# A change to a kernel

A Trainium2 kernel in raw Bass. Each change is traced through the code before it is run; then its result is given, and at the end why.

## The inputs

From the reference program:

~~~python
kernel_name = 'mk_seq_postln_d2_jaxref_r8_15b184'
~~~

The reference program's inputs, by name, type and shape:

~~~text
L0_attn_x: float32 [4, 1024, 128]
L0_attn_Wqkv: float32 [384, 128]
L0_attn_Wout: float32 [128, 128]
L0_ffn_Wg: float32 [8, 128]
L0_ffn_W1: float32 [8, 256, 128]
L0_ffn_W2: float32 [8, 256, 128]
L0_ffn_W3: float32 [8, 128, 256]
L1_attn_w_qkv: float32 [384, 128]
L1_attn_w_out: float32 [128, 128]
L1_attn_b_out: float32 [128]
L1_ffn_rW1: float32 [128, 256]
L1_ffn_rb1: float32 [256]
L1_ffn_rW2: float32 [256, 4]
L1_ffn_rb2: float32 [4]
L1_ffn_We1: float32 [4, 128, 512]
L1_ffn_be1: float32 [4, 512]
L1_ffn_We2: float32 [4, 512, 128]
L1_ffn_be2: float32 [4, 128]
~~~

## The kernel

This version passes the check below. Parts that the changes do not touch are left out, as marked.

~~~python
from contextlib import ExitStack
import numpy as np
import concourse.bass as bass
from concourse import mybir
ALU = mybir.AluOpType
ACT = mybir.ActivationFunctionType
AXX = mybir.AxisListType.X
F32 = mybir.dt.float32
F32R = mybir.dt.float32r
U32 = mybir.dt.uint32
P = 128
B, T, D, H = 4, 1024, 128, 16
DK = D // H
NTOK = B * T
CH = 512
TPC = CH // P
# ... lines 17 to 20 left out
G = H // HG
NG = B * G
SLOT = 32
# ... lines 24 to 41 left out
class Causal:
# ... lines 43 to 45 left out
    def __init__(self, sem):
# ... lines 47 to 67 left out
        last = {(qc, kt): (kt == self.last_kt[qc], kt) for qc, kt in ends}
        self.blocks_at = [sorted((b for b in ends if ends[b] == n), key=lambda b: (b[0], last[b]))
# ... lines 70 to 105 left out
class Full:
# ... lines 107 to 110 left out
    def __init__(self, sem):
        self.n = 1
        self.steps = [(qc, kt, qc * CH, CH, kt == KT - 1) for qc in range(CPB) for kt in range(KT)]
        self.S = len(self.steps)
        assert self.S % NP == 0 and self.S * PAIRS_STEP == PAIRS
        self.last = [s for s, x in enumerate(self.steps) if x[4]]
        self.E = HG * self.S
        self.gap = HG * (self.last[0] + 1)
# ... lines 119 to 147 left out
    def pairs_at(self, s, nxt):
# ... lines 149 to 151 left out
        return [(1, first + k) for k in range(PAIRS_STEP)] if nxt else []
class Chain:
    def __init__(self, eng, sem):
        self.eng, self.sem, self.base, self.n = eng, sem, 0, 0
    def at(self, base):
        self.base, self.n = base, 0
    def link(self, ins, apart=None):
        self.n += 1
        ins.then_inc(self.sem, 1)
        self.eng.wait_ge(self.sem, self.base + self.n)
        if apart is not None:
            self.eng.sem_inc(apart, 1)
def build_program(nc, d, out):
    with ExitStack() as ctx:
        def sb(name, shape, dt=F32):
            return ctx.enter_context(nc.sbuf_tensor(name, shape, dt))
        def sem(name):
            return ctx.enter_context(nc.semaphore(name))
        with ExitStack() as overlay:
            bank = [overlay.enter_context(nc.psum_tensor(f"bank{i}", [P, CH], F32)) for i in range(4)]
            pair = [overlay.enter_context(nc.psum_tensor(f"hid_pair{i}", [P, 2, CH], F32)) for i in range(2)]
            hbank = [pair[0][:, 0, :], pair[0][:, 1, :], pair[1][:, 0, :], pair[1][:, 1, :]]
        with ExitStack() as overlay:
            causal_o = [overlay.enter_context(nc.psum_tensor(f"causal_o{h}", [P, CH], F32)) for h in range(CPB)]
            triple = [overlay.enter_context(nc.psum_tensor(f"triple{i}", [P, 3, CH], F32)) for i in range(2)]
        with ExitStack() as overlay:
            sbank = [overlay.enter_context(nc.psum_tensor(f"score{i}", [P, CH], F32)) for i in range(SB)]
            full_o = overlay.enter_context(nc.psum_tensor("full_o", [P, CH], F32))
            ring = [overlay.enter_context(nc.psum_tensor(f"max_pair{i}", [P, 2, CH], F32)) for i in range(2)]
# ... lines 181 to 202 left out
        xt = [sb(f"xt{i}", [P, CH]) for i in range(2)]
        xt2 = xt[1]
# ... lines 205 to 208 left out
        with ExitStack() as overlay:
            rh = overlay.enter_context(nc.sbuf_tensor("rh", [P, 2, CH], F32))
# ... lines 211 to 220 left out
        sc8 = sb("sc8", [P, TPC, 8])
# ... lines 222 to 233 left out
        with ExitStack() as overlay:
            def osb(name, shape, dt=F32):
                return overlay.enter_context(nc.sbuf_tensor(name, shape, dt))
# ... lines 237 to 246 left out
        with ExitStack() as overlay:
            x_hi = [osb(f"x_hi{i}", [P, CH], F32R) for i in range(2)]
# ... lines 249 to 273 left out
        w_loaded = sem("w_loaded")
# ... lines 275 to 287 left out
        class Stage:
            def __init__(self, n):
                self.x_turned = sem(f"st{n}_x_turned")
                self.xt_ready = sem(f"st{n}_xt_ready")
# ... lines 292 to 302 left out
                self.norm = sem(f"st{n}_norm")
# ... lines 304 to 308 left out
                self.o_proj = sem(f"st{n}_o_proj")
# ... lines 310 to 318 left out
                self.x_upper = sem(f"st{n}_x_upper")
# ... lines 320 to 330 left out
                self.chain = sem(f"st{n}_chain")
                self.back_chain = sem(f"st{n}_back_chain")
# ... lines 333 to 347 left out
        stages = [Stage(n) for n in range(3)]
# ... lines 349 to 351 left out
        WEIGHTS = [(w_qkv1, "w_qkv1"), (wg, "wg"), (w3, "w3"), (rw1, "rw1"), (rb1, "rb1"), (rw2, "rw2"),
                   (be1, "be1"), (be2, "be2")]
        ALL_CONSTS = 16 * len(CONSTS)
        ALL_W = 16 * (len(WEIGHTS) + 2)
# ... lines 356 to 361 left out
        def pe_slot_scores(pe, L, i, p, n):
# ... lines 363 to 366 left out
            for bk, j, kt, q0, w, off in L.order_of(n):
                r, rows = slot_rows(j)
                last = nc.tensor.matmul(triple[n % 2][:, bk, off:off + w], k_st[p][rows, kt * P:(kt + 1) * P],
                                        q_st[p][rows, q0:q0 + w], start=True, stop=True, tile_position=(r, 0))
            last.then_inc(L.scores_ready, 1)
        def pe_slot_values(pe, L, i, p, n):
            for k, (qc, kt) in enumerate(L.blocks_at[n]):
                if k == 0:
                    pe.wait_ge(L.clip_done, L.N * i + n + 1)
                if kt == 0:
                    if qc == 0:
                        pe.wait_ge(L.v_staged, i + 1)
                    if not isinstance(i, int) or i > 0:
                        pe.wait_ge(L.o_saved, CPB * (i - 1) + qc + 1)
                for j in range(HG):
                    at, bk, off, c0, w = L.where[qc, kt, j]
                    last = nc.tensor.matmul(causal_o[qc][SLOT * j:SLOT * (j + 1), c0:c0 + w], v_st[p][:, kt, j, :],
                                            cprobs[at % CP][:, bk, off:off + w], start=(kt == 0),
                                            stop=(kt == L.last_kt[qc]), tile_position=(0, SLOT * j))
                last.then_inc(L.pv_done, 1)
        def pe_round(pe, L, i, p, nxt):
            for n in range(L.N):
                to = n + L.LEAD
                if to < L.N:
                    pe_slot_scores(pe, L, i, p, to)
# ... lines 392 to 397 stand in the diff
            pe_round(pe, L, 0, 0, True)
            with pe.Fori(0, NG // 2 - 1) as u:
                pe_round(pe, L, 2 * u + 1, 1, True)
                pe_round(pe, L, 2 * u + 2, 0, True)
            pe_round(pe, L, NG - 1, 1, False)
        def act_slot(act, L, i, n):
            if not isinstance(i, int) or i > 0 or n >= CP:
                act.wait_ge(L.pv_done, L.V * i + L.read_by(n - CP))
            act.wait_ge(L.scores_ready, L.N * i + n + 1)
            nc.scalar.activation(cprobs[n % CP][:, :, :], triple[n % 2][:, :, :], ACT.Exp,
                                 scale=SCALE).then_inc(L.exp_done, 1)
        def act_causal(act, L):
            for n in range(L.N):
                act_slot(act, L, 0, n)
            with act.Fori(1, NG) as i:
                for n in range(L.N):
                    act_slot(act, L, i, n)
        dve_chain = [None]
# ... lines 416 to 419 left out
                edge, plain = None, e
                if kind == "first":
                    edge, plain = e[:, :, 0:P], e[:, :, P:CH]
                    limit = bound[:, 0:1, :].broadcast_to([P, many, P])
                elif kind == "edges":
                    edge, plain = e[:, :, 0:2 * P], e[:, :, 2 * P:CH]
                    limit = bound[:, :, :].rearrange("p x c -> p (x c)")[:, None, :].broadcast_to([P, many, 2 * P])
                elif kind == "twins":
                    halves = e.rearrange("p b (x c) -> p (b x) c", c=2 * P)
                    edge, plain = halves[:, :, 0:P], halves[:, :, P:2 * P]
                    limit = bound[:, 0:1, :].broadcast_to([P, 2 * many, P])
                if edge is not None:
                    nc.vector.scalar_tensor_tensor(edge, edge, float(np.exp(-CLIP)), limit, ALU.max, ALU.min)
                ins = nc.vector.tensor_scalar(plain, plain, float(np.exp(-CLIP)), float(np.exp(CLIP)),
                                              ALU.max, ALU.min)
            ins.then_inc(L.clip_done, 1)
        def dve_save_o(dve, L, i, qc, blocks):
            dve.wait_ge(L.pv_done, blocks)
# ... lines 438 to 450 stand in the diff
            dve.wait_ge(fills, FILLS + 4 * L.n + 2)
            for p in range(2):
                nc.vector.memset(v_st[p][:, :, :, DK:DK + 1], 1.0).then_inc(fills, 1)
        def dve_rcp(dve, st, f):
            dve.wait_ge(st.s_loaded, 16 * (f + 1))
            if not isinstance(f, int) or f > 0:
                dve.wait_ge(st.rcp_kept, 16 * f)
            nc.vector.reciprocal(s_rcp[:, :], s_raw[:, :]).then_inc(st.rcp_done, 1)
        def dve_causal(dve, L):
            dve_round(dve, L, 0, False)
            dve_round(dve, L, 1, True)
# ... lines 462 to 468 stand in the diff
            src = v_all[:, bass.ds(b * KT, KT), bass.ds(g * HG * DK, HG * DK)].rearrange("p t (j c) -> p t j c", c=DK)
            nc.gpsimd.tensor_copy(v_st[p][:, :, :, 0:DK], src).then_inc(L.v_staged, 1)
        def pool_first_values(pool, L):
            pool.wait_ge(fills, FILLS + 4 * (L.n + 1))
            for p in range(2):
                pool_stage_v(pool, L, p, p)
        def pool_causal(pool, L):
            pool.wait_ge(stages[0].v_saved, 2 + CPB)
            pool_first_values(pool, L)
            for i in range(NG - 2):
                pool.wait_ge(L.pv_done, L.values_before(i + 1))
                pool_stage_v(pool, L, i + 2, i % 2)
            pool.wait_ge(L.scores_ready, L.N * NG)
            for p in range(2):
                nc.gpsimd.memset(k_st[p][:, :].bitcast(F32), 1.0).then_inc(layers[1].rows_set, 1)
                nc.gpsimd.memset(q_st[p][:, :].bitcast(F32), 0.0).then_inc(layers[1].rows_set, 1)
            nc.gpsimd.memset(zero_row[:, :], 0.0).then_inc(layers[1].rows_set, 1)
        def sp_load_causal(sp, L, i, p, heads=range(HG)):
# ... lines 487 to 521 left out
        def sp_causal(sp, L):
# ... lines 523 to 536 left out
            for i in range(4, NG - 2):
                next_round(i, i % 2)
                if i == 5:
                    for t, name in WEIGHTS:
                        sp.dma_start(t[tuple(slice(None) for _ in t.shape)], d[name]).then_inc(w_loaded, 16)
                    sp.dma_start(b_o1[:, :], d["b_o1"].broadcast_to([P, D])).then_inc(w_loaded, 16)
                    sp.dma_start(rb2[:, :], d["rb2"].broadcast_to([P, E1])).then_inc(w_loaded, 16)
# ... lines 544 to 549 left out
            sp_load_sums(sp, stages[1], L, 0, 0, 0)
            next_round(NG - 2, 0)
            next_round(NG - 1, 1)
            sp_keep_o(sp, L, NG - 2, 1)
            sp_load_o(sp, stages[1], L, 0, 0, 0)
            sp_load_sums(sp, stages[1], L, 1, 0, 1)
            sp_keep_o(sp, L, NG - 1, 0)
            sp_keep_o(sp, L, NG - 1, 1)
# ... lines 558 to 560 left out
        def pe_pair(pe, L, i, p, m, pos, slot):
# ... lines 562 to 564 left out
            for k, j in enumerate(heads):
                r, rows = slot_rows(j)
                last = nc.tensor.matmul(ring[slot][:, k, :], q_st[p][rows, qt * P:(qt + 1) * P],
                                        k_st[p][rows, half * CH:(half + 1) * CH], start=True, stop=True,
                                        tile_position=(r, 0))
            last.then_inc(L.ring_ready, 1)
# ... lines 571 to 581 left out
        def pe_full_values(pe, L, i, p, s, part):
# ... lines 583 to 590 left out
            for j in range(HG):
                last = nc.tensor.matmul(full_o[SLOT * j:SLOT * (j + 1), cols], v_st[p][:, kt, j, :],
# ... lines 593 to 595 left out
            if part == 1:
                last.then_inc(L.pv_done, 1)
        def pe_full_round(pe, L, i, p, nxt):
            k = 0
            base = L.ring_base(i)
            for s in range(L.S):
                to = s + AHEAD
                ahead = (i, p, to) if to < L.S else (i + 1, 1 - p, to - L.S) if nxt else None
                pairs = L.pairs_at(s, nxt)
# ... lines 605 to 615 left out
                if not nxt:
                    pe_early_front(pe, L, s)
        def first_pairs(L):
            return range(1 + max(m for ms in L.BESIDE_BACK.values() for m in ms), L.FIRST)
        def pe_pair_beside_back(pe, L, n):
            for m in L.BESIDE_BACK.get(n, ()):
# ... lines 622 to 624 left out
        def pe_full(pe, L):
# ... lines 626 to 630 left out
            for i in range(1, NG):
                pe_full_round(pe, L, i, i % 2, i < NG - 1)
# ... lines 633 to 644 left out
        def act_full_round(act, L, i, nxt):
            for s, (qc, kt, q0, w, last_step) in enumerate(L.steps):
# ... lines 647 to 649 left out
                elif nxt:
# ... lines 651 to 653 left out
                if not nxt and s == RH_AT:
                    act_beside(act, stages[2], plan[1].hidden, None, 0, 0, 1)
        def act_full(act, L):
# ... lines 657 to 660 left out
            with act.Fori(0, NG // 2 - 1) as u:
                act_full_round(act, L, 2 * u + 1, True)
                act_full_round(act, L, 2 * u + 2, True)
            act_full_round(act, L, NG - 1, False)
# ... lines 665 to 691 left out
        def dve_full_round(dve, L, i, nxt):
            k = 0
            base = L.ring_base(i)
            for s in range(L.S):
                for up, m in L.pairs_at(s, nxt):
# ... lines 697 to 702 left out
                if nxt and s == L.TURN_0:
                    dve_turn(dve, L, i + 1, 0)
        def dve_pair_beside_back(dve, L, n):
            for m in L.BESIDE_BACK.get(n, ()):
                dve_pair(dve, L, m, m, m % 2)
        def dve_full(dve, L):
# ... lines 709 to 715 left out
            with dve.Fori(0, NG // 2 - 1) as u:
                for k in range(2):
                    dve_full_round(dve, L, 2 * u + 1 + k, True)
            dve_rcp(dve, stages[2], 0)
            dve_full_round(dve, L, NG - 1, False)
        def pool_fill_values(pool, L):
            pool.wait_ge(stages[1].y_done, 2 * B * SPC)
# ... lines 723 to 727 left out
        def pool_full(pool, L):
            pool.wait_ge(stages[1].v_saved, CPB)
            pool_first_values(pool, L)
            pool_cut(pool, L, 0, 0)
            for i in range(NG - 2):
# ... lines 733 to 736 left out
            pool_cut(pool, L, NG - 2, 1)
            pool_cut(pool, L, NG - 1, 0)
            pool_cut(pool, L, NG - 1, 1)
# ... lines 740 to 760 left out
        def sp_full(sp, L):
# ... lines 762 to 767 left out
            with sp.Fori(0, NG // 2 - 1) as u:
# ... lines 769 to 776 left out
            sp_load_sums(sp, stages[2], L, 0, 0, 0)
            sp_keep_o(sp, L, NG - 2, 1)
            sp_load_o(sp, stages[2], L, 0, 0, 0)
            sp_load_aug(sp, L, NG - 1, 1, 1)
            sp_load_sums(sp, stages[2], L, 1, 0, 1)
            sp_keep_o(sp, L, NG - 1, 0)
            sp_keep_o(sp, L, NG - 1, 1)
        def pe_turn_tiles(dst, src):
            for t in range(TPC):
                last = nc.tensor.transpose(dst[:, t * P:(t + 1) * P], src[:, t, :], ident[:, :])
            return last
        def pe_qkv(st, w, x, par):
            for a in range(2):
                nc.tensor.matmul(hbank[2 * par + a], w[:, a, :], x[:, :], start=True, stop=True)
            for t in range(TPC):
                last = nc.tensor.matmul(bank[par][:, t * P:(t + 1) * P], x[:, t * P:(t + 1) * P], w[:, 2, :],
                                        start=True, stop=True)
            last.then_inc(st.qkv_ready, 1)
# ... lines 795 to 801 left out
                        "b h c n -> (b h) c n")
                    sp.dma_start(dst, src[:, :]).then_inc(st.stored, 16)
        STORES = 6 * 16
        def sp_store_pair(sp, st, c, b, hh):
            sp.wait_ge(st.halves_lo, 2 * (c + 1))
            sp.wait_ge(st.halves_hi, 2 * (c + 1))
            for a in range(2):
                for t, half in enumerate((qk_hi, qk_lo)):
                    n = slice(hh * CH, (hh + 1) * CH)
                    dst = q_scr0[b, :, t, n] if a == 0 else k_scr0[b, :, t, :, n]
                    sp.dma_start(dst, half[2 * hh + a][:, :]).then_inc(st.pair_stored[hh], 16)
        PAIR = 4 * 16
        class Beside:
            pass
        plan = [Beside(), Beside()]
        for pl, steps in ((plan[0], (2, 4, 6, 7, 8, 9, 1, 1, 3, 4, None, 5, 7, 9)),
                          (plan[1], (5, 7, None, None, None, None, 1, 1, 3, 6, 8, 11, 13, None))):
            (pl.y_turn, pl.norm2, pl.x2_turn, pl.q, pl.k, pl.v,
# ... lines 820 to 825 stand in the diff
        n_exp = [E0, E1]
        h_banks, h_lead = [2, 4], [1, 3]
        y_bank = [bank[0][:, :], bank[1][:, :]]
        def wait_used(eng, signal, count):
            if not isinstance(count, int) or count > 0:
                eng.wait_ge(signal, count)
        def slice_of(n):
            return slice(n * P, (n + 1) * P)
        def pe_hidden(pe, st, c, par, n, layer):
            pe.wait_ge(st.s_done, c * SPC + n + 1)
            if n == 0:
                pe.wait_ge(st.x_lower, c + 1)
            if layer == 0:
                pe.wait_ge(st.u_done, c * SPC + n + 1)
            for k in range(2 if layer == 0 else 1):
                for a, (w, x) in enumerate(((w_hi[k], x_hi[par]), (w_lo[k], x_hi[par]), (w_hi[k], x_lo[par]))):
                    last = nc.tensor.matmul(hbank[2 * k + n % h_banks[layer]], w[:, slice_of(n)], x[:, :], start=(a == 0),
# ... lines 843 to 850 stand in the diff
        def pe_beside(pe, st, n, back, front, par, layer):
            pl = plan[layer]
            if back is not None:
                if n == pl.y_turn:
                    pe.wait_ge(st.y_saved, back + 2)
                    if layer == 1:
                        pe.wait_ge(st.gate_t, min(back + 2, 2 * B))
                    for t in range(TPC):
                        last = nc.tensor.transpose(bank[3][:, slice_of(t)], y_sb[:, slice_of(t)], ident[:, :])
                    last.then_inc(st.y_turned, 1)
                if n == pl.x2_turn:
                    pe.wait_ge(st.norm2, back + 1)
                    if front is not None:
                        pe.wait_ge(st.gate_pre, front + 1)
                    pe_turn_tiles(bank[2], x_out).then_inc(st.xt2_turned, 1)
                for k, at in enumerate((pl.q, pl.k)):
                    if n == at:
                        pe.wait_ge(st.xt2_ready, back + 1)
                        if k == 1:
                            pe.wait_ge(st.rot_done, 2 * back + 1)
                        for a in range(2):
                            last = nc.tensor.matmul(bank[2 + a][:, :], w_qkv1[:, 2 * k + a, :], xt2[:, :],
                                                    start=True, stop=True)
                        last.then_inc(st.qk_ready, 1)
                if n == pl.v:
                    pe.wait_ge(st.rot_done, 2 * back + 2)
                    for t in range(TPC):
                        last = nc.tensor.matmul(bank[2][:, slice_of(t)], xt2[:, slice_of(t)], w_qkv1[:, 4, :],
                                                start=True, stop=True)
                    last.then_inc(st.v_ready, 1)
            if front is not None:
                lo, hi = front_banks(layer, front)
                if n == pl.o_proj:
                    pe.wait_ge(st.ot_ready, front + 1)
                    if layer == 0 and back is not None:
                        wait_used(pe, st.v_saved, back)
                    for t in range(TPC):
                        last = nc.tensor.matmul(lo[:, slice_of(t)], ot[:, slice_of(t)], w_o[layer][:, :],
                                                start=True, stop=True)
                    last.then_inc(st.o_proj, 1)
                if n == pl.x_turn:
                    pe.wait_ge(st.norm, front + 1)
                    pe_turn_tiles(turn_bank(layer, front), xs[front % 3]).then_inc(st.x_turned, 1)
                if n == pl.hidden:
                    pe.wait_ge(st.xt_ready, front + 1)
                    pe.wait_ge(st.x_upper, front + 1)
                    if back is not None:
                        pe.wait_ge(st.stats2, back + 1)
                    for f in range(2):
                        last = nc.tensor.matmul((lo, hi)[f], rw1[:, slice_of(f)], xt[0][:, :], start=True,
                                                stop=True)
                    last.then_inc(st.router_h, 1)
                if n == pl.router:
                    if layer == 0:
                        pe.wait_ge(st.xt_ready, front + 1)
                        for t in range(TPC):
                            last = nc.tensor.matmul(lo[:, t * 8:t * 8 + 8], xt[0][:, slice_of(t)], wg[:, :],
                                                    start=True, stop=True)
                    else:
                        pe.wait_ge(st.rh_ready, front + 1)
                        for t in range(TPC):
                            for f in range(2):
                                last = nc.tensor.matmul(lo[:, t * E1:(t + 1) * E1], rh[:, f, slice_of(t)],
                                                        rw2[:, f, :], start=(f == 0), stop=(f == 1))
                    last.then_inc(st.router_in, 1)
                if n == pl.g_turn:
                    pe_turn_gates(pe, st, front)
        def pe_turn_gates(pe, st, f):
            pe.wait_ge(st.gates, f + 1)
            for t in range(TPC):
                last = nc.tensor.transpose(bank[3][0:E0, slice_of(t)], gts[:, 0, t, :], ident[:, :])
            last.then_inc(st.gates_turned, 1)
        def pe_product(pe, st, c, n):
            pe.wait_ge(st.hid_ready, c * SPC + n + 1)
            nc.tensor.matmul(bank[0][:, :], w3[:, n, :], hid[n % 2][:, :], start=(n == 0),
                             stop=(n == SPC - 1)).then_inc(st.y_done, 1)
        def pe_split_product(pe, st, c, n):
            per = SPC // E1
# ... lines 929 to 931 left out
            pe.wait_ge(st.hid_ready, c * SPC + n + 1)
            hi, lo = hid_hi[n % HB], hid_lo[n % HB]
            for a, (w, x) in enumerate(((w_hi[1], hi), (w_lo[1], hi), (w_hi[1], lo))):
                last = nc.tensor.matmul(y_bank[e % 2], w[:, slice_of(n)], x[:, :], start=(f == 0 and a == 0),
                                        stop=(f == per - 1 and a == 2))
            last.then_inc(st.y_done, 1)
        def pe_chunk(pe, st, c, par, back, front, layer):
            for n in range(SPC):
                pe_beside(pe, st, n, back, front, 1 - par, layer)
# ... lines 941 to 943 left out
                if lead < SPC:
                    pe_hidden(pe, st, c, par, lead, layer)
                elif front is not None:
                    pe_hidden(pe, st, front, 1 - par, lead - SPC, layer)
                if layer == 0:
                    if n == 0:
                        pe.wait_ge(st.y_saved, c + 1)
                    pe_product(pe, st, c, n)
                else:
                    pe_split_product(pe, st, c, n)
        def pe_first_hidden(pe, st, layer):
            pe.wait_ge(w_lower, 2 * (layer + 1))
            for n in range(h_lead[layer]):
                pe_hidden(pe, st, 0, 0, n, layer)
        def pe_early_front(pe, L, s):
            st = stages[2]
            if s == EARLY[0]:
                pe.wait_ge(L.ring_free, PAIRS * NG)
            for n in EARLY_STEPS.get(s, ()):
# ... lines 963 to 970 stand in the diff
            pe_chunk(pe, st, 0, 0, None, 1, layer)
            for u in range(B - 1):
                pe_chunk(pe, st, 2 * u + 1, 1, 2 * u, 2 * u + 2, layer)
                pe_chunk(pe, st, 2 * u + 2, 0, 2 * u + 1, 2 * u + 3, layer)
            pe_chunk(pe, st, 2 * B - 1, 1, 2 * B - 2, None, layer)
            for n in range(SPC):
                pe_beside(pe, st, n, 2 * B - 1, None, 0, layer)
                if layer == 0:
                    pe_pair_beside_back(pe, layers[1], n)
        def act_beside(act, st, n, back, front, par, layer):
            pl = plan[layer]
            if back is not None:
                if n == pl.x2_turn:
                    act.wait_ge(st.xt2_turned, back + 1)
                    nc.scalar.activation(xt2[:, :], bank[2][:, :], ACT.Copy).then_inc(st.xt2_ready, 1)
                if layer == 0 and n in (pl.k, pl.v):
                    a = 0 if n == pl.k else 1
                    act.wait_ge(st.rot_sum, 2 * back + a + 1)
                    act.wait_ge(st.done, back + 1)
# ... lines 990 to 996 stand in the diff
                if n == pl.hidden:
                    act.wait_ge(st.router_h, front + 1)
                    for f in range(2):
                        last = nc.scalar.activation(rh[:, f, :], front_banks(layer, front)[f], ACT.Gelu, bias=rb1[:, f:f + 1])
                    last.then_inc(st.rh_ready, 1)
                if layer == 0 and n == pl.router + 1:
                    act.wait_ge(st.gate_pre, front + 1)
                    nc.scalar.activation(p12[:, 1, :], lead[:, :], ACT.Exp).then_inc(st.gate_exp, 1)
                if n == pl.g_turn:
                    act_save_gates(act, st, front)
        def act_save_gates(act, st, f):
            act.wait_ge(st.gates_turned, f + 1)
            wait_used(act, st.gates_kept, 16 * f)
            nc.scalar.activation(gate_rows[:, :], bank[3][0:E0, :], ACT.Copy).then_inc(st.gate_t, 1)
        def act_aside(act, st, c, n, back, front, par, layer):
            act_beside(act, st, n, back, front, par, layer)
        def act_chunk(act, st, c, par, back, front, layer):
            for n in range(SPC):
                act.wait_ge(st.h_ready, c * SPC + n + 1)
                wait_used(act, st.hid_ready, c * SPC + n - 1)
                if layer == 0:
                    nc.scalar.activation(act_s[n % 2][:, :], hbank[n % 2], ACT.Silu).then_inc(st.s_done, 1)
                else:
                    wait_used(act, st.y_done, c * SPC + n - HB + 1)
                    nc.scalar.activation(hid_hi[n % HB][:, :], hbank[n % h_banks[1]], ACT.Gelu, bias=be1[:, n:n + 1])
                    nc.scalar.activation(act_s[n % 2][:, :], hbank[n % h_banks[1]], ACT.Gelu,
# ... lines 1023 to 1028 left out
                elif not isinstance(c, int) or c > 0:
                    act_aside(act, st, c - 1, m + SPC, None, c, par, layer)
            if layer == 0:
                act.wait_ge(st.y_done, (c + 1) * SPC)
                nc.scalar.activation(y_sb[:, :], bank[0][:, :], ACT.Copy).then_inc(st.y_saved, 1)
        def act_end(act, st, layer):
            for n in range(SPC) if layer == 0 else ():
                act_beside(act, st, n, None, 0, 0, layer)
                if n == plan[layer].o_turn:
# ... lines 1038 to 1042 left out
                act_chunk(act, st, 2 * u + 1, 1, 2 * u, 2 * u + 2, layer)
                act_chunk(act, st, 2 * u + 2, 0, 2 * u + 1, 2 * u + 3, layer)
            act_chunk(act, st, 2 * B - 1, 1, 2 * B - 2, None, layer)
            for n in range(SPC - LATE[layer], SPC):
                act_aside(act, st, 2 * B - 1, n, None, None, 0, layer)
            for n in range(SPC):
                act_beside(act, st, n, 2 * B - 1, None, 0, layer)
        def dve_stats(c_, x, k, signal):
            for t in range(TPC):
                ins = nc.vector.bn_stats(st6[:, k, t, :], x[:, t, :])
            c_.link(ins, apart)
            for t in range(TPC):
                ins = nc.vector.bn_aggr(mv[:, k, t, :], st6[:, k, t, :])
            ins.then_inc(signal, 1)
        def dve_normalise(x, o, k):
            for t in range(TPC):
                ins = nc.vector.tensor_scalar(o[:, t, :], x[:, t, :], mv[:, k, t, 0:1], rstd[:, k, t:t + 1],
                                              ALU.subtract, ALU.mult)
            return ins
# ... lines 1062 to 1068 stand in the diff
            else:
                lg = front_banks(1, c)[0][:, 0:TPC * E1].rearrange("p (t e) -> p t e", e=E1)
                ch.link(nc.vector.tensor_tensor(sc8[:, :, 0:E1], lg, rb2[:, None, :].broadcast_to([P, TPC, E1]), ALU.add))
                ch.link(nc.vector.tensor_reduce(lead[:, :], sc8[:, :, 0:E1], AXX, ALU.max))
                nc.vector.tensor_tensor(sc8[:, :, 0:E1], sc8[:, :, 0:E1],
                                        lead[:, :, None].broadcast_to([P, TPC, E1]),
                                        ALU.subtract).then_inc(st.gate_pre, 1)
        def dve_best(ch):
            for t in range(TPC):
                ins = nc.vector.max(mx8[:, t, :], sc8[:, t, :])
            ch.link(ins, apart)
            for t in range(TPC):
                ins = nc.vector.max_index(ix8[:, t, :], mx8[:, t, :], sc8[:, t, :])
            ch.link(ins)
            ch.link(nc.vector.tensor_copy(ixf[:, :, :], ix8[:, :, :]))
        def dve_weights(dve, ch, st, c, layer):
            dve.wait_ge(st.gate_exp, c + 1)
            if layer == 0:
                ch.link(nc.vector.tensor_scalar(p12[:, 0, :], p12[:, 1, :], 1.0, None, ALU.add))
                ch.link(nc.vector.reciprocal(p12[:, 0, :], p12[:, 0, :]))
                ch.link(nc.vector.tensor_tensor(p12[:, 1, :], p12[:, 1, :], p12[:, 0, :], ALU.mult))
            else:
                ch.link(nc.vector.tensor_reduce(lead[:, :], e_sm[:, :, :], AXX, ALU.add))
                ch.link(nc.vector.reciprocal(lead[:, :], lead[:, :]))
                ch.link(nc.vector.tensor_tensor(sc8[:, :, 0:E1], e_sm[:, :, :],
                                                lead[:, :, None].broadcast_to([P, TPC, E1]), ALU.mult), apart)
                dve_best(ch)
                ch.link(nc.vector.tensor_copy(p12[:, :, :], mx8[:, :, 0:2].rearrange("p t k -> p k t")))
        def dve_spread(ch, st):
            ch.link(nc.vector.tensor_tensor(
# ... lines 1099 to 1101 left out
            ch.link(nc.vector.tensor_tensor(gts[:, :, :, :], gts[:, :, :, :],
                                            p12[:, :, :, None].broadcast_to([P, 2, TPC, E0]), ALU.mult))
            nc.vector.tensor_tensor(gts[:, 0, :, :], gts[:, 0, :, :], gts[:, 1, :, :], ALU.add).then_inc(st.gates, 1)
        def dve_beside(dve, st, n, back, front, par, layer):
            pl = plan[layer]
            fc, bc = dve_front[0], dve_back[0]
            if back is not None:
                if n == pl.y_turn:
                    bc.at(back * BACK_LINKS)
                    dve.wait_ge(st.y_turned, back + 1)
                    bc.link(nc.vector.tensor_tensor(res[1][:, :, :], xs[back % 3][:, :, :],
                                                    bank[3][:, :].rearrange("p (t c) -> p t c", c=D), ALU.add))
                    dve_stats(bc, res[1], 1, st.stats2)
                    assert bc.n == BACK_LINKS
                if n == pl.norm2:
# ... lines 1117 to 1126 left out
                for a, at in enumerate((pl.q, pl.k)):
                    if n == at:
                        dve.wait_ge(st.qk_ready, 2 * back + a + 1)
                        half = slice(par * CH, (par + 1) * CH)
                        nc.vector.tensor_tensor(rot[2 * a][:, :], bank[2][:, :], rope_a[:, half], ALU.mult)
                        nc.vector.tensor_tensor(rot[2 * a + 1][:, :], bank[3][:, :], rope_b[:, half],
                                                ALU.mult).then_inc(st.rot_done, 1)
                if n == pl.v:
                    dve.wait_ge(st.v_ready, back + 1)
                    dve.sem_inc(apart, 1)
                    nc.vector.tensor_copy(v_all[:, bass.ds(back * TPC, TPC), :],
                                          bank[2][:, :].rearrange("p (t c) -> p t c", c=D)).then_inc(st.v_saved, 1)
# ... lines 1139 to 1142 left out
            if front is not None:
                if n == pl.o_turn - 1:
                    if layer == 0:
                        dve.wait_ge(st.o_loaded, 2 * 16 * (front + 1))
                        nc.vector.tensor_tensor(ot[:, :], o_raw[:, :], o_rcp[:, :], ALU.mult).then_inc(st.ot_ready, 1)
                if n == (pl.o_turn - 1 if front == 0 else 10):
                    dve_rcp(dve, st, front + 1)
                if n == pl.o_proj:
                    fc.at(front * FRONT_LINKS[layer] + layer)
                    dve.wait_ge(st.o_proj, front + 1)
                    dve.sem_inc(apart, 1)
                    fc.link(nc.vector.tensor_tensor(res[0][:, :, :], x_tm[:, bass.ds(front * TPC, TPC), :],
                                                    front_banks(layer, front)[0].rearrange("p (t c) -> p t c", c=D),
                                                    ALU.add))
                    if layer == 1:
                        fc.link(nc.vector.tensor_tensor(res[0][:, :, :], res[0][:, :, :],
                                                        b_o1[:, None, :].broadcast_to([P, TPC, D]), ALU.add))
                    dve_stats(fc, res[0], 0, st.stats)
                if n == pl.norm:
# ... lines 1162 to 1171 stand in the diff
                if n == pl.router:
                    dve_top2(dve, fc, st, front, layer)
                if n == pl.weigh:
                    dve_weights(dve, fc, st, front, layer)
                if n == pl.weigh + layer:
                    dve_spread(fc, st)
                    assert fc.n == FRONT_LINKS[layer], fc.n
        BACK_LINKS = 2
        FRONT_LINKS = [11, 14]
        dve_front, dve_back = [None], [None]
        def dve_weigh(dve, st, c, e):
            dve.wait_ge(st.gate_in[e // 2], 16 * (c + 1))
            dve.wait_ge(st.y_done, c * SPC + (e + 1) * (SPC // E1))
            if e == 0:
                wait_used(dve, st.y_turned, c)
            elif e > 1:
                dve.wait_ge(st.y_sum, 2 * c + e - 1)
            nc.vector.scalar_tensor_tensor((y_sb if e == 0 else y_tmp)[:, :], y_bank[e % 2], be2[:, e:e + 1],
                                           gate_all[e // 2][:, e % 2, :], ALU.add, ALU.mult).then_inc(st.y_used, 1)
        def dve_chunk(dve, st, c, par, back, front, layer):
            per = SPC // n_exp[layer]
            for n in range(SPC):
                e = n // per
                if layer == 0:
                    if e % 2 == 0 and n % per == 0:
                        dve.wait_ge(st.gate_in[e // 2], 16 * (c + 1))
                    wait_used(dve, st.y_done, c * SPC + n - 1)
                    dve.wait_ge(st.h_ready, c * SPC + n + 1)
                    nc.vector.tensor_tensor(lin_u[n % 2][:, :], hbank[2 + n % 2], gate_all[e // 2][:, e % 2, :],
                                            ALU.mult).then_inc(st.u_done, 1)
                    dve.wait_ge(st.u_done, NS + c * SPC + n + 1)
                    dve.wait_ge(st.s_done, h_banks[layer] + c * SPC + n + 1)
                    nc.vector.tensor_tensor(hid[n % 2][:, :], act_s[n % 2][:, :], lin_u[n % 2][:, :],
                                            ALU.mult).then_inc(st.hid_ready, 1)
                else:
                    wait_used(dve, st.y_done, c * SPC + n - HB + 1)
                    dve.wait_ge(st.s_done, h_banks[layer] + c * SPC + n + 1)
                    nc.vector.tensor_tensor(hid_lo[n % HB][:, :], act_s[n % 2][:, :], hid_hi[n % HB][:, :].bitcast(F32),
                                            ALU.subtract).then_inc(st.hid_ready, 1)
                    if n % per == WEIGH_AT and (n > per or back is not None):
                        dve_weigh(dve, st, c if n > per else back, (e - 1) % E1)
                m = n - LATE[layer]
                if m >= 0:
                    dve_beside(dve, st, m, back, front, 1 - par, layer)
# ... lines 1216 to 1231 stand in the diff
                                                ALU.subtract).then_inc(w_lower, 1)
            if layer == 0:
                dve.wait_ge(rope_loaded, 16 * 2)
            else:
                dve.wait_ge(layers[1].o_saved, CPB * NG)
            dve_chunk(dve, st, 0, 0, None, 1, layer)
            for u in range(B - 1):
                dve_chunk(dve, st, 2 * u + 1, 1, 2 * u, 2 * u + 2, layer)
                dve_chunk(dve, st, 2 * u + 2, 0, 2 * u + 1, 2 * u + 3, layer)
            dve_chunk(dve, st, 2 * B - 1, 1, 2 * B - 2, None, layer)
            if layer == 1:
                dve_weigh(dve, st, 2 * B - 1, E1 - 1)
            if layer == 0:
                dve.wait_ge(st.hid_ready, 2 * B * SPC)
            for n in range(SPC):
                dve_beside(dve, st, n, 2 * B - 1, None, 1, layer)
                if layer == 0:
                    dve_pair_beside_back(dve, layers[1], n)
        def pool_rstd(pool, pc, wait, sig, k, val):
            pool.wait_ge(wait, val)
            pool.sem_inc(apart_pool, 1)
            pc.link(nc.gpsimd.tensor_scalar(rstd[:, k, :], mv[:, k, :, 1], EPS, None, ALU.add))
# ... lines 1254 to 1261 left out
        def pool_gate_exp(pool, st, f):
            pool.wait_ge(st.gate_pre, f + 1)
            nc.gpsimd.tensor_tensor(e_sm[:, :, :], euler[:, :].rearrange("p (t e) -> p t e", e=E1), sc8[:, :, 0:E1],
                                    ALU.pow).then_inc(st.gate_exp, 1)
        def pool_divide(pool, st, f):
            pool.wait_ge(st.o_loaded, 2 * 16 * (f + 1))
            wait_used(pool, st.o_proj, f)
# ... lines 1269 to 1275 left out
        def pool_experts0(pool, st):
            pc = Chain(pool, st.pool_chain)
# ... lines 1278 to 1285 left out
        def pool_experts1(pool, st):
            pc = Chain(pool, st.pool_chain)
# ... lines 1288 to 1304 left out
        def _(sp):
# ... lines 1306 to 1308 left out
            st = stages[0]
# ... lines 1310 to 1328 left out
            st = stages[1]
# ... lines 1330 to 1333 left out
            def load_gates(st, c, pairs):
                for k in pairs:
                    if c > 0 and st is stages[1]:
                        sp.wait_ge(st.u_done, NS + (c - 1) * SPC + (k + 1) * (SPC // (E0 // 2)))
# ... lines 1338 to 1368 left out
            st = stages[2]
# ... lines 1370 to 1391 left out
        def _(pool):
# ... lines 1393 to 1395 left out
            pool_experts0(pool, stages[1])
            pool_full(pool, layers[1])
            pool_experts1(pool, stages[2])
        @block.scalar
        def _(act):
            st = stages[0]
            with act.Fori(0, B) as u:
                for par in range(2):
                    c = 2 * u + par
                    act.wait_ge(st.x_turned, c + 1)
                    nc.scalar.activation(xt[par][:, :], bank[3 - par][:, :], ACT.Copy).then_inc(st.xt_ready, 1)
                    act.wait_ge(st.qkv_ready, c + 1)
                    act.wait_ge(st.pair_stored[par], PAIR * (u + 1))
                    for a in range(2):
                        nc.scalar.activation(qk_hi[2 * par + a][:, :].bitcast(F32R), hbank[2 * par + a],
                                             ACT.Copy).then_inc(st.halves_hi, 1)
            act_causal(act, layers[0])
            act.wait_ge(w_loaded, ALL_W)
            act_end(act, stages[1], 0)
            act_full(act, layers[1])
            act_end(act, stages[2], 1)
        @block.vector
        def _(dve):
            dve.sem_inc(layers[1].pv_done, NP)
            for layer, st in enumerate(stages[1:]):
# ... lines 1421 to 1423 left out
            dve.sem_inc(stages[1].u_done, NS)
            for par in range(2):
                dve.sem_inc(stages[0].pair_stored[par], PAIR)
            dve.sem_inc(stages[0].v_saved, 2)
            dve_fill_values(dve, layers[0])
            st = stages[0]
            with dve.Fori(0, B) as u:
                for par in range(2):
                    c = 2 * u + par
                    dve.wait_ge(st.qkv_ready, c + 1)
                    for a in range(2):
                        dve.wait_ge(st.halves_hi, 2 * c + a + 1)
                        nc.vector.tensor_tensor(qk_lo[2 * par + a][:, :].bitcast(F32R), hbank[2 * par + a],
                                                qk_hi[2 * par + a][:, :], ALU.subtract).then_inc(st.halves_lo, 1)
                    nc.vector.tensor_copy(v_all[:, bass.ds(c * TPC, TPC), :],
                                          bank[par][:, :].rearrange("p (t c) -> p t c", c=D)).then_inc(st.v_saved, 1)
            dve.wait_ge(const_loaded, ALL_CONSTS)
            dve_causal(dve, layers[0])
            dve.wait_ge(w_loaded, ALL_W)
            dve_end(dve, stages[1], 0)
            dve_full(dve, layers[1])
            dve_end(dve, stages[2], 1)
        @block.tensor
        def _(pe):
            pe.wait_ge(first_loaded, 16 * len(FIRST))
            st = stages[0]
            for u in range(B):
                for par in range(2):
                    c = 2 * u + par
                    pe.wait_ge(st.x_in[x_group[c]], 16 * len(X_GROUPS[x_group[c]]))
                    for t in range(TPC):
                        last = nc.tensor.transpose(bank[3 - par][:, t * P:(t + 1) * P], x_tm[:, c * TPC + t, :],
                                                   ident[:, :])
                    last.then_inc(st.x_turned, 1)
                    pe.wait_ge(st.xt_ready, c + 1)
                    pe.wait_ge(st.v_saved, c + 1)
                    pe_qkv(st, w_qkv0, xt[par], par)
# ... lines 1461 to 1463 left out
            pe.wait_ge(w_loaded, ALL_W)
            pe_end(pe, stages[1], 0)
            pe_full(pe, layers[1])
            pe_end(pe, stages[2], 1)
# ... lines 1468 to 1513 left out
~~~

## The check

Each version is built for the chip and then run in the instruction-level simulator with its race detector on. The run must end, and the outputs must be finite and agree with the reference within bounds. A version can fail by a data race, a semaphore race, a deadlock, NaN or inf, wrong values, a read of memory that it has not written, or a refusal by the build. The simulator fills memory that was never written with NaN and refuses most reads of bytes that still belong to an earlier tile. The race detector takes semaphore waits and drains, with what follows from them, as order. Queue order serves between TensorE's matmuls and transposes, except in the row-tile case below; on another engine it does not order a compute instruction's write after an earlier compute instruction's read, whatever the distance. It also counts as data races, when nothing orders them, two engines on one PSUM bank and 32-partition quadrant, reads included; two matmuls from different row tiles of one tiling mode into one bank and quadrant; and two Pool instructions in which different Q7 cores both read or both write the same 16 partitions, the cores being counted from each operand's start partition. A wait on an engine's compute instruction covers its earlier compute instructions. Most reads of SBUF or PSUM bytes last written under another tensor's name are refused, padding included.

## Change 1, to the kernel above

~~~diff
--- before.py
+++ after.py
@@ -392,6 +392,10 @@
                 elif nxt:
                     pe_slot_scores(pe, L, i + 1, 1 - p, to - L.N)
                 pe_slot_values(pe, L, i, p, n)
+                if not nxt:
+                    for m in EARLY0_PE.get(n, ()):
+                        pe.wait_ge(w_loaded, ALL_W)
+                        pe_beside(pe, stages[1], m, None, 0, 0, 0)
         def pe_causal(pe, L):
             for n in range(L.LEAD):
                 pe_slot_scores(pe, L, 0, 0, n)
@@ -438,13 +442,16 @@
             if not isinstance(i, int) or i > 0:
                 dve.wait_ge(L.o_kept[qc], 16 * i)
             nc.vector.tensor_copy(o_sb[qc][:, :], causal_o[qc][:, :]).then_inc(L.o_saved, 1)
-        def dve_round(dve, L, i, prev):
+        def dve_round(dve, L, i, prev, last=False):
             for n in range(L.N):
                 dve_clip(dve, L, i, n)
                 if prev and n == L.SAVE_PREV:
                     dve_save_o(dve, L, i - 1, 1, L.V * i)
                 if n == L.SAVE_0:
                     dve_save_o(dve, L, i, 0, L.V * i + L.first_chunk)
+                if last:
+                    for m in EARLY0_DVE.get(n, ()):
+                        dve_beside(dve, stages[1], m, None, 0, 0, 0)
         def dve_fill_values(dve, L):
             for p in range(2):
                 nc.vector.memset(v_st[p][:, :, :, :], 0.0).then_inc(fills, 1)
@@ -462,7 +469,8 @@
             with dve.Fori(2, NG - 1) as i:
                 dve_round(dve, L, i, True)
             dve_rcp(dve, stages[1], 0)
-            dve_round(dve, L, NG - 1, True)
+            dve_front[0] = Chain(dve, stages[1].chain)
+            dve_round(dve, L, NG - 1, True, True)
             dve_save_o(dve, L, NG - 1, 1, L.V * NG)
         def pool_stage_v(pool, L, i, p):
             b, g = bg(i)
@@ -820,6 +828,8 @@
              pl.o_turn, pl.o_proj, pl.norm, pl.x_turn, pl.hidden, pl.router, pl.weigh, pl.g_turn) = steps
         SPC = NH
         GATES_AT, WEIGH_AT = 1, 3
+        EARLY0_PE = {7: (plan[0].o_proj,), 9: (plan[0].x_turn,), 10: (plan[0].router,)}
+        EARLY0_DVE = {7: (plan[0].o_turn - 1,), 8: (plan[0].o_proj,), 9: (plan[0].norm,), 10: (plan[0].x_turn,)}
         EARLY = (3, 7, 9, 12)
         EARLY_STEPS = {s: [n] for s, n in zip(EARLY, (plan[1].o_proj, plan[1].x_turn, plan[1].hidden, plan[1].router))}
         RH_AT = 10
@@ -843,8 +853,8 @@
                                             stop=(a == 2))
             last.then_inc(st.h_ready, 1)
         def front_banks(layer, front):
-            if layer == 1 and front == 0:
-                return hbank[0], hbank[1]
+            if front == 0:
+                return (hbank[0], hbank[1]) if layer == 1 else (bank[0][:, :], bank[0][:, :])
             return bank[2][:, :], bank[3][:, :]
         def turn_bank(layer, front):
             return front_banks(layer, front)[1 - layer]
@@ -963,8 +973,7 @@
                 pe_beside(pe, st, n, None, 0, 0, 1)
         def pe_end(pe, st, layer):
             if layer == 0:
-                for n in range(SPC):
-                    pe_beside(pe, st, n, None, 0, 0, layer)
+                pe_beside(pe, st, plan[0].g_turn, None, 0, 0, 0)
             else:
                 pe.wait_ge(st.gate_pre, 1)
             pe_first_hidden(pe, st, layer)
@@ -990,7 +999,7 @@
                     nc.scalar.activation(qk_hi[a][:, :].bitcast(F32R), rot[2 * a][:, :],
                                          ACT.Copy).then_inc(st.halves_hi, 1)
             if front is not None:
-                if n == pl.x_turn and (layer == 0 or front > 0):
+                if n == pl.x_turn and front > 0:
                     act.wait_ge(st.x_turned, front + 1)
                     nc.scalar.activation(xt[0][:, :], turn_bank(layer, front), ACT.Copy).then_inc(st.xt_ready, 1)
                     nc.scalar.activation(x_hi[par][:, :], turn_bank(layer, front), ACT.Copy).then_inc(st.x_upper, 1)
@@ -1062,7 +1071,7 @@
         def dve_top2(dve, ch, st, c, layer):
             dve.wait_ge(st.router_in, c + 1)
             if layer == 0:
-                ch.link(nc.vector.tensor_copy(sc8[:, :, :], bank[2][:, 0:TPC * 8].rearrange("p (t e) -> p t e", e=8)),
+                ch.link(nc.vector.tensor_copy(sc8[:, :, :], front_banks(0, c)[0][:, 0:TPC * 8].rearrange("p (t e) -> p t e", e=8)),
                         apart)
                 dve_best(ch)
                 nc.vector.tensor_tensor(lead[:, :], mx8[:, :, 1], mx8[:, :, 0], ALU.subtract).then_inc(st.gate_pre, 1)
@@ -1162,10 +1171,10 @@
                     dve.wait_ge(st.rstd, front + 1)
                     dve_normalise(res[0], xs[front % 3], 0).then_inc(st.norm, 1)
                 if n == pl.x_turn:
-                    if layer == 1 and front == 0:
+                    if front == 0:
                         dve.wait_ge(st.x_turned, 1)
-                        nc.vector.tensor_copy(xt[0][:, :], turn_bank(1, 0)).then_inc(st.xt_ready, 1)
-                        nc.vector.tensor_copy(x_hi[0][:, :], turn_bank(1, 0)).then_inc(st.x_upper, 1)
+                        nc.vector.tensor_copy(xt[0][:, :], turn_bank(layer, 0)).then_inc(st.xt_ready, 1)
+                        nc.vector.tensor_copy(x_hi[0][:, :], turn_bank(layer, 0)).then_inc(st.x_upper, 1)
                     dve.wait_ge(st.x_upper, front + 1)
                     nc.vector.tensor_tensor(x_lo[par][:, :], xt[0][:, :], x_hi[par][:, :].bitcast(F32),
                                             ALU.subtract).then_inc(st.x_lower, 1)
@@ -1216,16 +1225,19 @@
                 elif not isinstance(c, int) or c > 0:
                     dve_beside(dve, st, m + SPC, None, c, par, layer)
         def dve_end(dve, st, layer):
-            dve_front[0], dve_back[0] = Chain(dve, st.chain), Chain(dve, st.back_chain)
+            dve_back[0] = Chain(dve, st.back_chain)
             if layer == 1:
+                dve_front[0] = Chain(dve, st.chain)
                 dve_front[0].link(nc.vector.memset(sc8[:, :, E1:8], -1.0))
+            early = [m for ms in EARLY0_DVE.values() for m in ms]
             for n in range(SPC):
-                dve_beside(dve, st, n, None, 0, 0, layer)
+                if layer == 1 or n not in early:
+                    dve_beside(dve, st, n, None, 0, 0, layer)
                 if layer == 1 and n == 0:
                     for k in range(2):
                         dve.wait_ge(raw_loaded[k], 32)
                         nc.vector.tensor_copy(w_hi[k][:, :], w_raw[k][:, :]).then_inc(w_upper, 1)
-                if n == plan[layer].norm:
+                if n == (plan[0].weigh, plan[1].norm)[layer]:
                     for k in range(2):
                         dve.wait_ge(w_upper, 2 * layer + k + 1)
                         nc.vector.tensor_tensor(w_lo[k][:, :], w_raw[k][:, :], w_hi[k][:, :].bitcast(F32),
~~~

### Trace

1. The diff in order.
 - `pe_round`: in the last causal round (`nxt` False), after slot n's values, PE waits `w_loaded` and runs `pe_beside(pe, stages[1], m, None, 0, 0, 0)`.
 - `dve_round`: with `last`, runs `dve_beside` steps after the clip and saves of slot n.
 - `dve_causal`: the `stages[1].chain` Chain is made before the last round.
 - `EARLY0_PE`, `EARLY0_DVE`: slot-to-step maps.
 - `front_banks`: layer 0, front 0 now gives `bank[0]` twice, instead of `bank[2]`, `bank[3]`.
 - `pe_end`: layer 0 keeps only the `g_turn` step.
 - `act_beside`: ACT no longer makes `xt[0]` and `x_hi` for front 0.
 - `dve_top2`: reads `front_banks(0, c)[0]`.
 - `dve_beside`: DVE makes `xt[0]` and `x_hi[0]` for front 0 in both layers.
 - `dve_end`: skips the early steps, and moves the layer 0 `w_lo` work from step 3 to step 7.

2. Step numbers. `plan[0]` gives o_turn 1, o_proj 1, norm 3, x_turn 4, hidden None, router 5, weigh 7, g_turn 9. So PE runs o_proj after slot 7, x_turn after slot 9, router after slot 10. DVE runs step 0 at slot 7, step 1 at slot 8, step 3 at slot 9, step 4 at slot 10. The causal work is 4 heads times 4608 columns, 18432, over 1536 per slot. That gives 12 slots if packing is full, so n runs 0 to 11. `L.N`, `LEAD` and `SAVE_0` are in left-out lines.

3. Is `bank[0]` free when o_proj writes it? Both `bank[0]` and `causal_o[0]` are the first tensor of their PSUM overlay, so they share a bank. The last reader for qc 0 is the copy in `dve_save_o(dve, L, i, 0, ...)` at `SAVE_0`. PE waits `st.ot_ready` 1, raised by DVE's `ot` multiply at slot 7. If `SAVE_0` is at most 7, that wait covers the copy, since it is an earlier DVE instruction. The first chunk is 5120 columns, so this is plausible. The remaining value matmuls of qc 1 go to `causal_o[1]`, another bank.

4. Does DVE step 0 stall for ever? It waits `o_loaded` 32, then `dve_rcp(..., 1)` waits `s_loaded` 32 and `rcp_kept` 16. SP issues `sp_load_o` and `sp_load_sums(..., 1, 0, 1)` after `sp_keep_o(sp, L, NG - 2, 1)` and before `sp_keep_o(sp, L, NG - 1, 0)`. The former depends on DVE's save at `SAVE_PREV`, which must come before slot 7; that constant is unseen. The first reciprocal was issued before the round. No cycle appears on the printed lines.

5. Does norm stall? DVE step 3 at slot 9 waits `st.rstd` 1 from Pool. Pool first passes `pool.wait_ge(L.scores_ready, L.N * NG)`. PE issues the slot n+LEAD scores at the top of iteration n. With LEAD 2, the slot 11 scores precede PE's wait on `st.norm` at n = 9, and Pool goes on. With LEAD 1 they would come at n = 10, behind that wait, and the three engines would lock. The value of `LEAD` is not printed; the choice of slot 9 for x_turn fits 2. This stays a lesser possibility.

6. The handshake by slot. PE 7 waits `ot_ready`, from DVE 7. DVE 8 clips, then waits `o_proj` 1, from PE 7. DVE 9 clips, so PE 9 can do its values, and then waits `rstd`. PE 9 waits `norm`. DVE 10 clips, then waits `x_turned` 1, from PE 9. PE 10 needs clip 10, already issued, then waits `xt_ready` 1. Apart from step 5 this moves forward.

7. Each reuse of `bank[0]` needs its readers finished. From o_proj to x_turn: the reader is DVE's add into `res[0]`. PE waits `pe.wait_ge(st.norm, front + 1)`, raised by a later DVE instruction, which covers the add.

8. From x_turn to router: the readers are now two DVE copies,
 `nc.vector.tensor_copy(xt[0][:, :], turn_bank(layer, 0)).then_inc(st.xt_ready, 1)` and
 `nc.vector.tensor_copy(x_hi[0][:, :], turn_bank(layer, 0)).then_inc(st.x_upper, 1)`.
 Here `turn_bank(0, 0)` is `front_banks(0, 0)[1]`, which is `bank[0]`. The router writes `lo[:, t * 8:t * 8 + 8]`, and `lo` is also `bank[0]`, columns 0 to 31, all 128 partitions. Does the PE wait for both copies? In the layer 0 branch the only wait is `pe.wait_ge(st.xt_ready, front + 1)`. The first copy meets it; the second comes after it on DVE and is not covered.

9. Could another wait on PE cover the `x_hi` copy? Between x_turn and router PE runs `pe_slot_values` for slot 10. Its `clip_done` wait is met by clip 10, issued before DVE's step 4, and `w_loaded` comes from DMA. The wait on `x_upper` stands only at `n == pl.hidden`, which is None for layer 0. The `x_lower` wait is in `pe_hidden`, after the router. So nothing orders the two: PE writes `bank[0]` while DVE streams 512 columns out of it. Before the change the router wrote `bank[2]` and the turn used `bank[3]`, so `xt_ready` alone was enough. The Trainium skill's PSUM page says TensorE writing and VectorE reading one bank and quadrant at once is a collision that the hardware does not arbitrate. Columns 0 to 31 also overlap as a plain write after read.

10. Remaining places. `dve_top2` in `dve_end` waits `router_in` 1 and reads `bank[0]`; the next writer, `pe_product`, waits `hid_ready`, raised by later DVE work. The Chain persists from `dve_causal` into step 5 with `fc.at(0)` set at o_proj, so its count goes on. The `g_turn` write to `bank[3]` follows `gates` and all causal values. `w_lower` still precedes `pe_first_hidden`. The early `x_hi[0]` write lies in an SBUF overlay whose partners are not printed, so nothing is claimed there.

11. Weighing. The unordered `x_hi` copy against the router matmul rests wholly on printed lines and holds on every schedule. The lock over `LEAD` and the overlay of `x_hi` are only possible. The forecast is that the race detector will report PE's router write against DVE's read of `bank[0]`.

Verdict before the run: it fails with a data race (chance of passing: 4 in 100).

### Result

The version failed with a data race.

~~~text
PsumBankConflict: PSUM bank conflict (core 0): PE WRITE(bank0) and the earlier DVE READ(bank0) both use PSUM bank 0, partitions 0-31, and nothing orders them: the earlier instruction is DVE instruction #507 and engine PE is only synchronized with DVE instructions through #506.
Prior Instruction I-4294 : DVE TensorCopy out=[dt.float32r@x_hi0_set:[[512, 128], [1, 512]]] in=[dt.float32@bank0_set:[[512, 128], [1, 512]]]  update:S[st1_x_upper]++1
Current Instruction I-8113 :  PE Matmult wait:S[st1_xt_ready]>=1 out=[dt.float32@bank0_set:[[512, 128], [1, 8]]] in=[dt.float32@wg_set:[[8, 128], [1, 8]], dt.float32@xt0_set:[[512, 128], [1, 128]]] start_tensor_calc=True stop_tensor_calc=True tile_size=(128, 128) tile_position=(0, 0) 
~~~

## Trying a fix

Steps 8 and 9 found this fault. DVE instruction #507 is the `x_hi0` copy, which raises `st1_x_upper`; the Matmult waits only `S[st1_xt_ready]>=1`, which reaches #506. The repair must make PE wait for `x_upper` before the router.

~~~diff
--- before.py
+++ after.py
@@ -914,4 +914,5 @@
                     if layer == 0:
                         pe.wait_ge(st.xt_ready, front + 1)
+                        pe.wait_ge(st.x_upper, front + 1)
                         for t in range(TPC):
                             last = nc.tensor.matmul(lo[:, t * 8:t * 8 + 8], xt[0][:, slice_of(t)], wg[:, :],
~~~

The wait covers DVE's second read of `bank[0]` and every earlier one. DVE issues both copies before it waits on anything from the router, and for later fronts ACT raises `x_upper` right after `xt_ready`, so no cycle forms. `dve_top2` and `pe_product` are ordered by `router_in` and `hid_ready`. What remains is the unprinted SBUF overlay of `x_hi`, `x_lo` and the expert buffers, where a hidden second fault could show; passing is likelier. Chance of passing: 82 in 100.

The patched version passed the check.

The run confirms that the added wait removes the reported conflict and that no second fault shows in the check; the patched version was not run on a chip. The patch cures the fault and keeps the whole early front. For later fronts the wait is more than needed: their turn uses `bank[3]` and their router `bank[2]`, so there it orders the router after ACT's `x_hi` copy although the two share no bank. A wait limited to front 0 is untried.

## Why change 1 failed

The rule is that the next write to a bank and quadrant must be ordered after every earlier read there by another engine. Where the readers are instructions of one engine, a wait on the last of them covers the rest. The Trainium skill's PSUM page adds that TensorE writing and VectorE reading one bank and quadrant together is a collision that the hardware does not arbitrate. Before the change separate banks for turn and router protected these lines. A chip would be exposed too (not run): that page gives an error status and mostly wrong data for the colliding reader.

The trace in hindsight. Steps 8 and 9 decided it, and both hold. Two figures hold against the code: the step numbers from the `plan[0]` tuple, and router columns 0 to 31, four tiles of 8.

Steps 2 to 5 leaned on left-out lines: the slot count, `SAVE_0`, `SAVE_PREV` and `LEAD`. Step 4 asks too much where it says that the save at `SAVE_PREV` must come before slot 7: `dve_round` places the saves of a slot before its early step, so slot 7 itself would do. Step 5's possible lock is settled in the simulator: the patched version keeps the same slots and differs by one wait, and it does not deadlock there. The same pass answers step 10's open overlay of `x_hi[0]` as far as the checker goes.

To carry over. When a change puts two uses of a PSUM tile into one bank, or splits its evacuation into several instructions with separate semaphores, check that the next writer is ordered after every reader, directly or through other waits, and not only after the first. With readers on several engines, each of them needs such an order.
